# Causal multi-head attention block with LayerNorm and a quantised ternary layer

A Trainium2 kernel in raw Bass, and a series of changes to it. Each change is traced through the code, then its result is given.

The kernel normalises 2048 rows of 128 features, runs 16 causal heads in eight pairs, and in the last pair applies a second normalisation and a quantised ternary product. A pair has 40 units (a query block against a key tile) and 80 items (pieces of the row maximum). The tensor engine fills `max_ps`, `st_ps`, `o_ps` and the shared bank `misc`; the scalar engine takes exponentials into a ring of five `probs` buffers, gpsimd masks the diagonal tiles, and gpsimd and the vector engine add up the softmax sums. `EVENTS` and `LAST_EVENTS` place the projections, shifts, sums and outputs among the units, and `BEFORE` lists the prologue up to unit 7 of the first pair. Semaphore thresholds, most of them computed by `Pair.count`, order the buffers across the engines.

## The inputs

The reference program's inputs, by name, type and shape:

~~~text
L0_attn_x: float32 [1, 2048, 128]
L0_attn_Wq: float32 [128, 1024]
L0_attn_Wk: float32 [128, 1024]
L0_attn_Wv: float32 [128, 1024]
L0_attn_Wo: float32 [1024, 128]
L0_attn_bo: float32 [128]
L0_ffn_ternary_weight: int32 [128, 128]
L0_ffn_bias: float32 [128]
L0_ffn_act_scale: float32 []
~~~

## The kernel

This version passes the check below. Parts that the changes do not touch are left out, as marked.

~~~python
from contextlib import ExitStack
import numpy as np
import concourse.bass as bass
from concourse import mybir
F32 = mybir.dt.float32
F32R = mybir.dt.float32r
I32 = mybir.dt.int32
ALU = mybir.AluOpType
ACT = mybir.ActivationFunctionType
AX = mybir.AxisListType
P = 128
SEQ, DIM = 2048, 128
HEADS, HEAD = 16, 64
PAIRS = HEADS // 2
BLOCK = 512
BLOCKS = SEQ // BLOCK
TILES = SEQ // P
PER_BLOCK = BLOCK // P
UNITS = sum(PER_BLOCK * (b + 1) for b in range(BLOCKS))
ITEMS = 2 * UNITS
AHEAD = 44
RING = 5
FIRST = 8
SHARED = {2, 3}
SMALLEST_N = 256
MASKED = -1e30
LOWEST = -3e38
SCALE = 1.0 / 8.0
EPS = 1e-5
QB = 127.0
ROUND = 1.5 * 2.0 ** 23
HI, LO = 0, 1
A, B = 0, 1
UNIT = [(b, j) for b in range(BLOCKS) for j in range(PER_BLOCK * (b + 1))]
ITEM = [(b, h, r, ch) for b in range(BLOCKS) for h in (A, B) for r in range(PER_BLOCK) for ch in range(b + 1)]
UNIT0 = [UNIT.index((b, 0)) for b in range(BLOCKS)]
ITEM_END = [max(k for k, it in enumerate(ITEM) if it[0] == b) + 1 for b in range(BLOCKS)]
EVENTS = {
    2: ("sum", -1, 3), 5: ("out", -1, 3), 6: ("sum", 0, 0), 7: ("shift", 0, 2), 8: ("k", 1, 0),
    9: ("out", 0, 0), 10: ("q", 1, 0), 11: ("k", 1, 1), 13: ("q", 1, 1), 14: ("sum", 0, 1), 15: ("v", 1, 0),
    16: ("k", 1, 2), 17: ("out", 0, 1), 18: ("q", 1, 2), 19: ("shift", 0, 3), 20: ("v", 1, 1), 22: ("k", 1, 3),
    23: ("v", 1, 2), 24: ("q", 1, 3), 25: ("shift", 1, 0), 26: ("sum", 0, 2), 27: ("v", 1, 3), 28: ("v", 1, 4),
    29: ("out", 0, 2), 30: ("v", 1, 5), 31: ("shift", 1, 1), 32: ("v", 1, 6), 34: ("v", 1, 7),
}
LAST_EVENTS = {
    16: ("qturn", 0, 0), 18: ("prod", 0, 0), 25: ("qturn", 0, 1), 27: ("prod", 0, 1), 37: ("qturn", 0, 2),
    38: ("prod", 0, 2), 49: ("qturn", 0, 3), 50: ("prod", 0, 3),
}
PER_PAIR = {"k": BLOCKS, "q": BLOCKS, "v": TILES // 4, "shift": BLOCKS, "sum": BLOCKS, "out": BLOCKS,
            "qturn": 0, "prod": 0}
EVENT_KINDS = tuple(PER_PAIR)
BEFORE = [
    ("ln", 0), ("turn", 0), ("k", 0), ("ln", 1), ("end", "k", 0), ("q", 0), ("turn", 1), ("end", "q", 0),
    ("items", 0, 4), ("v", 0), ("items", 4, 8), ("shift", 0), ("v", 1), ("turn", 2), ("k", 1), ("end", "k", 1),
    ("turn", 3), ("q", 1), ("end", "q", 1), ("unit", 0), ("items", 8, 12), ("k", 2), ("items", 12, 16),
    ("end", "k", 2), ("unit", 1), ("q", 2), ("items", 16, 20), ("end", "q", 2), ("unit", 2), ("v", 2),
    ("items", 20, 24), ("shift", 1), ("v", 3), ("unit", 3), ("items", 24, 28), ("k", 3), ("items", 28, 32),
    ("end", "k", 3), ("q", 3), ("unit", 4), ("items", 32, 36), ("end", "q", 3), ("v", 4), ("items", 36, 40),
    ("unit", 5), ("v", 5), ("items", 40, 44), ("v", 6), ("items", 44, 48), ("unit", 6), ("v", 7),
    ("items", 48, 54), ("sum", 0), ("items", 54, 57), ("end", "sum", 0), ("unit", 7), ("items", 57, 60),
    ("shift", 2),
]
BESIDE = [e for e in BEFORE[:BEFORE.index(("unit", 1))] if e[0] == "q"]
POOL_HELPS = [e for e in BEFORE if e in [(kind, c) for kind in "kq" for c in range(2, BLOCKS)]]
class Pair:
    def __init__(self, off, i=None):
        self.off, self.i = off, i
    def __add__(self, n):
        return Pair(self.off + n, self.i)
    @property
    def parity(self):
        return self.off % 2
    @property
    def exists(self):
        return self.off >= 0 and (self.i is not None or self.off < PAIRS)
    @property
    def is_last(self):
        return self.i is None and self.off == PAIRS - 1
    @property
    def index(self):
        return self.off if self.i is None else self.i * 2 + self.off
    def count(self, per_pair, c):
        least = per_pair * self.off + c
        if self.i is None:
            return least if least > 0 else None
        assert least > 0, (per_pair, self.off, c)
        return self.i * (2 * per_pair) + least
def wait(eng, sem, value):
    if value is not None:
        eng.wait_ge(sem, value)
def at_step(pair, s):
    return (pair + 1, s - UNITS) if s >= UNITS else (pair, s)
def events_at(pair, s):
    now, u = at_step(pair, s)
    if u in EVENTS:
        kind, rel, arg = EVENTS[u]
        if (now + rel).exists and not (kind == "v" and (now + rel).parity):
            return [(kind, now + rel, arg)]
    if pair.is_last and s in LAST_EVENTS:
        kind, rel, arg = LAST_EVENTS[s]
        return [(kind, pair, arg)]
    return []
def items_at(pair, s):
    now, u = at_step(pair, s)
    found = []
    for k in (2 * u + AHEAD, 2 * u + AHEAD + 1):
        of, k = (now + 1, k - ITEMS) if k >= ITEMS else (now, k)
        if of.exists:
            found.append((of, k))
    return found
def first_column(b, j):
    return P * max(0, j - PER_BLOCK * b)
def build(nc, x, wq, wk, wv, wo, bo, tw, fbias, ascale, out):
    with ExitStack() as ctx:
        def sb(name, shape, dt=F32):
            return ctx.enter_context(nc.sbuf_tensor(name, shape, dt))
        def ps(name, shape):
            return ctx.enter_context(nc.psum_tensor(name, shape, F32))
        def sem(name):
            return ctx.enter_context(nc.semaphore(name))
# ... lines 121 to 205 left out
        ACC_POOL = [PER_BLOCK * (b + 1) - 1 if b else 0 for b in range(BLOCKS)]
        ACC_POOL0 = [sum(ACC_POOL[:b]) for b in range(BLOCKS)]
        ACC_POOL_PAIR = sum(ACC_POOL)
        QY_DMAS = 16 * (2 + 2 * PER_BLOCK)
        def is_shared(pair, b):
            return b in SHARED or (pair.is_last and b == BLOCKS - 1)
        def shared_count(pair, b, n):
            blocks = [c for c in sorted(SHARED) if c < b]
            return pair.count(sum(ACC_POOL[c] for c in SHARED), sum(ACC_POOL[c] for c in blocks) + n)
        def acc_ready(eng, pair, b):
            if is_shared(pair, b):
                wait(eng, acc_shared, shared_count(pair, b, ACC_POOL[b]))
            if b == 0:
                wait(eng, acc_dve, pair.count(PER_BLOCK, PER_BLOCK))
            else:
                wait(eng, acc_pool, pair.count(ACC_POOL_PAIR, ACC_POOL0[b] + ACC_POOL[b]))
        def wait_probs(eng, pair, u):
            b, j = UNIT[u]
            if j < PER_BLOCK * b:
                wait(eng, probs_done, pair.count(UNITS, u + 1))
            else:
                wait(eng, diagonal_done, pair.count(TILES, j + 1))
        def probs_summed(eng, pair, u):
            b, j = UNIT[u]
            if is_shared(pair, b):
                wait(eng, acc_shared, shared_count(pair, b, max(j, 1)))
            if b == 0:
                wait(eng, acc_dve, pair.count(PER_BLOCK, j + 1))
            else:
                wait(eng, acc_pool, pair.count(ACC_POOL_PAIR, ACC_POOL0[b] + max(j, 1)))
        def normalise(eng, ts):
            for t in ts:
                ins = eng.tensor_scalar(xn[:, t, :], x_sb[:, t, :], mean_var[:, t, 0:1], inv[:, t:t + 1],
                                        ALU.subtract, ALU.mult)
            return ins
        def lows(kind, pair, arg):
            at = slice(BLOCK * arg, BLOCK * (arg + 1))
            his = (kx if kind == "k" else qx)[pair.parity]
            to = ky[pair.parity] if kind == "k" else his
            a, b = (slice(0, HEAD), slice(HEAD, P)) if kind == "k" else (slice(HEAD, P), slice(0, HEAD))
            return ((to[A][a, at], his[A][0:HEAD, at].bitcast(F32), slice(0, HEAD)),
                    (to[B][b, at], his[B][HEAD:P, at].bitcast(F32), slice(HEAD, P)))
        def unit_before(pair, u, n):
            return (pair, u - n) if u >= n else (pair + -1, u - n + UNITS)
        def prev_event(pair, s):
            for t in range(s - 1, s - 1 - UNITS, -1):
                got = events_at(pair, t) if t >= 0 else events_at(pair + -1, t + UNITS)
                if got:
                    return got[0]
        def before_prev(n):
            beside = BEFORE[n] in BESIDE
            for e in reversed(BEFORE[:n]):
                if e[0] in EVENT_KINDS and (e in BESIDE) == beside:
                    return e[0], Pair(0), e[1]
        def bank(kind, pair, arg):
            first = pair.i is None and pair.off == 0
            return o_ps if first and (kind, arg) in BESIDE else misc
        def event_gone(pe, kind, pair, arg):
            if pair.i is None and pair.off == 0 and (kind, arg) in POOL_HELPS:
                pe.wait_ge(spare_full, POOL_HELPS.index((kind, arg)) + 1)
            else:
                wait(pe, drained[kind], pair.count(PER_PAIR[kind], arg + 1))
        block = ctx.enter_context(nc.Block())
        def all_steps(eng, step):
            with eng.Fori(0, PAIRS // 2 - 1) as i:
                for off in range(2):
                    for s in range(FIRST, FIRST + UNITS):
                        step(Pair(off, i), s)
            for s in range(FIRST, FIRST + UNITS):
                step(Pair(PAIRS - 2), s)
            for s in range(FIRST, max(LAST_EVENTS) + 2):
                step(Pair(PAIRS - 1), s)
        @block.sync
        def _(sp):
            def load_qkv(pair):
                for n, w in enumerate((wq, wk)):
                    sp.dma_start(w_raw[:, n, :], w.rearrange("k (n c) -> k n c", c=P)[:, pair.index, :]
                                 ).then_inc(wraw_in, 16)
                if not pair.parity:
                    couple = pair.off // 2 if pair.i is None else pair.i + pair.off // 2
                    sp.dma_start(w_raw[:, 2:4, :].rearrange("k n c -> k (n c)"),
                                 wv.rearrange("k (n c) -> k n c", c=2 * P)[:, couple, :]).then_inc(wraw_in, 16)
            def move_v(pair):
                wait(sp, values_done, pair.count(UNITS, UNIT0[BLOCKS - 1] + 1))
                sp.dma_start(v_sb[1][:, :, :], xn[:, :, :]).then_inc(v_moved, 16)
            def load_wo(pair):
                sp.dma_start(wo_sb[pair.parity][:, :], wo.rearrange("(n p) d -> p n d", p=P)[:, pair.index, :]
                             ).then_inc(wo_in[pair.parity], 16)
            def double_k(pair, c):
                wait(sp, hi_done["k"], pair.count(2 * BLOCKS, 2 * c + 2))
                at = slice(BLOCK * c, BLOCK * (c + 1))
                ka, kb = kx[pair.parity]
                sp.dma_start(ka[HEAD:P, at].bitcast(F32), ka[0:HEAD, at].bitcast(F32)).then_inc(k_twice[c], 16)
                sp.dma_start(kb[0:HEAD, at].bitcast(F32), kb[HEAD:P, at].bitcast(F32)).then_inc(k_twice[c], 16)
            def fill_qy(pair, b):
                wait(sp, scores_done, pair.count(UNITS, UNIT0[b - 1] if b >= 2 else (UNIT0 + [UNITS])[b + 3] - UNITS))
                if pair.i is None:
                    wait(sp, hi_done["q"], pair.count(2 * BLOCKS, 2 * b + 2))
                at = slice(BLOCK * b, BLOCK * (b + 1))
                (qa, qb), (ya, yb), rows = qx[pair.parity], qy[b % 2], shift[b % 2]
                sp.dma_start(ya[0:HEAD, :].bitcast(F32), qa[0:HEAD, at].bitcast(F32)).then_inc(qy_in[b % 2], 16)
                sp.dma_start(yb[HEAD:P, :].bitcast(F32), qb[HEAD:P, at].bitcast(F32)).then_inc(qy_in[b % 2], 16)
                wait(sp, drained["shift"], pair.count(BLOCKS, b + 1))
                for r in range(PER_BLOCK):
                    cols = slice(P * r, P * (r + 1))
# ... lines 311 to 315 left out
            for c in range(BLOCKS):
                ts = slice(PER_BLOCK * c, PER_BLOCK * (c + 1))
                sp.dma_start(x_sb[:, ts, :], x_dram[:, ts, :]).then_inc(x_in[c], 16)
                if c == 0:
                    load_qkv(Pair(0))
            sp.dma_start(bo_sb[:, :], bo.rearrange("(p o) -> p o", o=1)).then_inc(small_in, 16)
            sp.dma_start(fbias_sb[:, :], fbias.rearrange("(o d) -> o d", o=1).to_broadcast((P, DIM))).then_inc(small_in, 16)
            sp.dma_start(scale_sb[:, :], ascale.to_broadcast((P, 1))).then_inc(small_in, 16)
# ... lines 324 to 333 left out
            def step(pair, s):
                now, u = at_step(pair, s)
                for kind, of, arg in events_at(pair, s):
                    if kind == "prod":
                        sp.wait_ge(drained["prod"], arg + 1)
                        ts = slice(PER_BLOCK * arg, PER_BLOCK * (arg + 1))
                        sp.dma_start(out_dram[:, ts, :], xn[:, ts, :]).then_inc(out_done, 16)
# ... lines 341 to 356 left out
        def _(pe):
            def project(kind, pair, c):
                n = "qk".index(kind)
                at = slice(BLOCK * c, BLOCK * (c + 1))
                if c == 0:
                    wait(pe, w_done, pair.count(1, 1))
                to = bank(kind, pair, c)
                pe.matmul(to[:, :], w_split[:, HI, n, :], xT[HI][:, at], start=True, stop=False)
                pe.matmul(to[:, :], w_split[:, HI, n, :], xT[LO][:, at], start=False, stop=False)
                pe.matmul(to[:, :], w_split[:, LO, n, :], xT[HI][:, at], start=False, stop=True
                          ).then_inc(filled[kind], 1)
            def project_v(pair, n):
                if n == 0:
                    wait(pe, w_done, pair.count(1, 1))
                for half in range(2):
                    at = slice(P * (2 * n + half), P * (2 * n + half + 1))
                    to = misc[:, 2 * P * half:2 * P * (half + 1)]
                    w_hi2, w_lo2 = (w_split[:, part, 2:4, :].rearrange("p n c -> p (n c)") for part in (HI, LO))
                    pe.matmul(to, xT[HI][:, at], w_hi2, start=True, stop=False, skip_group_check=True)
                    pe.matmul(to, xT[HI][:, at], w_lo2, start=False, stop=False, skip_group_check=True)
                    mm = pe.matmul(to, xT[LO][:, at], w_hi2, start=False, stop=True, skip_group_check=True)
                mm.then_inc(filled["v"], 1)
            def event(kind, pair, arg, before):
                if before:
                    event_gone(pe, *before)
                if kind in ("k", "q"):
                    project(kind, pair, arg)
                elif kind == "v":
                    project_v(pair, arg)
                elif kind == "shift":
                    wait(pe, row_max_done, pair.count(BLOCKS, arg + 1))
                    pe.transpose(misc[0:2 * PER_BLOCK, 0:P], row_max[arg % 2][:, :], ident[:, :]
                                 ).then_inc(filled["shift"], 1)
                elif kind == "sum":
                    acc_ready(pe, pair, arg)
                    pe.matmul(misc[0:HEAD, :], ones[:, :], acc[arg % 2][:, A, :], start=True, stop=True)
                    pe.matmul(misc[HEAD:P, :], ones[:, :], acc[arg % 2][:, B, :], start=True, stop=True
                              ).then_inc(filled["sum"], 1)
                elif kind == "out" and pair.is_last:
                    pe.wait_ge(drained["out"], BLOCKS * (PAIRS - 2) + arg + 1)
                    for r in range(PER_BLOCK):
                        at = slice(P * r, P * (r + 1))
                        pe.matmul(misc[:, at], yT[:, BLOCK * arg:BLOCK * (arg + 1)][:, at], ident[:, :],
                                  start=True, stop=False, skip_group_check=True)
                        if r == 0:
                            pe.wait_ge(o_scaled, BLOCKS * (PAIRS - 1) + arg + 1)
                            if arg == 0:
                                wait(pe, wo_in[pair.parity], wo_loads(pair))
                        mm = pe.matmul(misc[:, at], o_norm[:, at], wo_sb[pair.parity][:, :], start=False, stop=True,
                                       skip_group_check=True)
                    mm.then_inc(filled["out"], 1)
                elif kind == "out":
                    wait(pe, o_scaled, pair.count(BLOCKS, arg + 1))
                    if arg == 0:
                        wait(pe, wo_in[pair.parity], wo_loads(pair))
                    pe.matmul(misc[:, :], wo_sb[pair.parity][:, :], o_norm[:, :], start=True, stop=True
                              ).then_inc(filled["out"], 1)
                elif kind == "qturn":
                    pe.wait_ge(quant_done, arg + 1)
                    for r in range(PER_BLOCK):
                        mm = pe.transpose(misc[:, P * r:P * (r + 1)], quant[:, P * r:P * (r + 1)], ident[:, :])
                    mm.then_inc(filled[kind], 1)
                elif kind == "prod":
                    pe.wait_ge(twt_done, 1)
                    for r in range(PER_BLOCK):
                        mm = pe.matmul(misc[:, P * r:P * (r + 1)], quantT[:, P * r:P * (r + 1)], twT[:, :],
                                       start=True, stop=True, skip_group_check=True)
                    mm.then_inc(filled[kind], 1)
            def wo_loads(pair):
                n = pair.off // 2 + 1
                return 16 * n if pair.i is None else pair.i * 16 + 16 * n
            def item(pair, k):
                b, h, r, ch = ITEM[k]
                if h == A and r == 0 and ch == 0:
                    wait(pe, drained["q"], pair.count(BLOCKS, b + 1))
                    wait(pe, k_twice[b], pair.count(32, 32))
                wait(pe, max_taken, pair.count(ITEMS, k - 1))
                w = BLOCK if ch < b else max(SMALLEST_N, P * (r + 1))
                pe.matmul(max_ps[k % 2][:, 0:w], qx[pair.parity][h][:, BLOCK * b + P * r:BLOCK * b + P * (r + 1)],
                          kx[pair.parity][h][:, BLOCK * ch:BLOCK * ch + w], start=True, stop=True
                          ).then_inc(max_made, 1)
            def scores(pair, u):
                b, j = UNIT[u]
                if j == 0:
                    wait(pe, drained["k"], pair.count(BLOCKS, b + 1))
                    wait(pe, qy_in[b % 2], pair.count(2 * QY_DMAS, (b // 2 + 1) * QY_DMAS))
                of, v = unit_before(pair, u, 2)
                wait(pe, probs_done, pair.count(UNITS, u - 1))
                c0 = min(first_column(b, j), BLOCK - SMALLEST_N)
                keys = slice(P * j, P * (j + 1))
                for h in (A, B):
                    to = st_ps[u % 2][:, h, :]
                    pe.matmul(to[:, c0:BLOCK], kx[pair.parity][h][:, keys],
                              qx[pair.parity][h][:, BLOCK * b + c0:BLOCK * (b + 1)],
                              start=True, stop=False, skip_group_check=True)
                    mm = pe.matmul(to[:, c0:BLOCK], ky[pair.parity][h][:, keys], qy[b % 2][h][:, c0:BLOCK],
                                   start=False, stop=True, skip_group_check=True)
                mm.then_inc(scores_done, 1)
            def values(pair, u):
                b, j = UNIT[u]
                if j == 0:
                    if not pair.parity:
                        wait(pe, drained["v"], pair.count(TILES // 4, PER_BLOCK // 2 * (b + 1)))
                    elif b == 0:
                        wait(pe, v_moved, pair.count(8, 8))
# ... lines 462 to 469 left out
                                   skip_group_check=True)
                mm.then_inc(values_done, 1)
            pe.wait_ge(consts, 1)
            for n, e in enumerate(BEFORE):
                if e[0] == "turn":
                    c = e[1]
                    pe.wait_ge(xn_done, c + 1)
                    for r in range(PER_BLOCK):
                        mm = pe.transpose(st_ps[c // 2][:, c % 2, P * r:P * (r + 1)], xn[:, PER_BLOCK * c + r, :],
                                          ident[:, :])
                    mm.then_inc(xt_turned, 1)
                elif e[0] == "items":
                    for k in range(e[1], e[2]):
                        item(Pair(0), k)
                elif e[0] == "unit":
                    if e[1] == 0:
                        pe.wait_ge(consts, 3)
                        pe.wait_ge(xlo_done, BLOCKS)
                    scores(Pair(0), e[1])
                    if e[1] == 1:
                        event_gone(pe, BESIDE[-1][0], Pair(0), BESIDE[-1][1])
                    if e[1]:
                        values(Pair(0), e[1] - 1)
                elif e[0] in EVENT_KINDS:
                    if e[0] in ("k", "q", "v"):
                        pe.wait_ge(xlo_done, e[1] + 1 if e[0] != "v" else e[1] // 2 + 1)
                    if e == ("sum", 0):
                        pe.wait_ge(dconsts, 1)
                    event(e[0], Pair(0), e[1], before_prev(n))
                if e == ("turn", BLOCKS - 1):
                    pe.wait_ge(tw_done, 1)
                    pe.wait_ge(max_taken, max([e[2] for e in BEFORE[:n] if e[0] == "items"]))
                    pe.transpose(max_ps[0][:, 0:P], tw_f[:, :], ident[:, :]).then_inc(twt_turned, 1)
                    pe.wait_ge(twt_done, 1)
            pe.wait_ge(consts, 4)
            def step(pair, s):
                now, u = at_step(pair, s)
                if now.exists:
                    scores(now, u)
                for of, k in items_at(pair, s):
                    item(of, k)
                of, v = unit_before(now, u, 1)
                if of.exists and (now.exists or u == 0):
                    values(of, v)
                for kind, of, arg in events_at(pair, s):
                    event(kind, of, arg, prev_event(pair, s))
            all_steps(pe, step)
        @block.scalar
        def _(act):
            def event(kind, pair, arg):
                at = slice(BLOCK * arg, BLOCK * (arg + 1))
                if kind in ("k", "q"):
                    wait(act, filled[kind], pair.count(BLOCKS, arg + 1))
                    to = (kx if kind == "k" else qx)[pair.parity]
                    x = bank(kind, pair, arg)
                    act.copy(to[A][0:HEAD, at], x[0:HEAD, :]).then_inc(hi_done[kind], 1)
                    act.copy(to[B][HEAD:P, at], x[HEAD:P, :]).then_inc(hi_done[kind], 1)
                elif kind == "v":
                    wait(act, filled["v"], pair.count(TILES // 4, arg + 1))
                    tiles = slice(2 * arg, 2 * arg + 2)
                    both = misc.rearrange("p (t n c) -> p t n c", t=2, n=2)
                    act.copy(v_sb[0][:, tiles, :], both[:, :, 0, :])
                    wait(act, v_moved, pair.count(8, 0))
                    act.copy(xn[:, tiles, :], both[:, :, 1, :]).then_inc(drained["v"], 1)
                elif kind == "shift":
                    wait(act, qy_in[arg % 2], pair.count(2 * QY_DMAS, (arg // 2) * QY_DMAS))
                    wait(act, filled["shift"], pair.count(BLOCKS, arg + 1))
                    act.mul(shift[arg % 2][:, :], misc[0:2 * PER_BLOCK, 0:P], -1.0).then_inc(drained["shift"], 1)
                elif kind == "qturn":
                    act.wait_ge(filled["qturn"], arg + 1)
                    act.copy(quantT[:, :], misc[:, :]).then_inc(drained["qturn"], 1)
            def take_root(ts, n):
                act.wait_ge(var_done, n)
                act.activation(root[:, ts], mean_var[:, ts, 1], ACT.Sqrt, bias=eps[:, :], scale=0.25
                               ).then_inc(root_done, 1)
            def exp(pair, u):
                b, j = UNIT[u]
                c0 = first_column(b, j)
                wait(act, scores_done, pair.count(UNITS, u + 1))
                wait(act, values_done, pair.count(UNITS, u + 1 - RING))
                of, v = unit_before(pair, u, RING)
                if of.exists:
                    probs_summed(act, of, v)
                act.activation(probs[u % RING][:, :, c0:BLOCK], st_ps[u % 2][:, :, c0:BLOCK], ACT.Exp,
                               scale=SCALE).then_inc(probs_done, 1)
            def copy_out(pair, b):
                wait(act, values_done, pair.count(UNITS, UNIT0[b] + PER_BLOCK * (b + 1)))
                wait(act, o_scaled, pair.count(BLOCKS, b))
                act.copy(o_raw[:, :], o_ps[:, :]).then_inc(o_copied, 1)
            def unit(now, u):
                for b in range(BLOCKS):
                    of = now if b < BLOCKS - 1 else now + -1
                    if u == (UNIT0[b] + PER_BLOCK * (b + 1) + 1) % UNITS and of.exists:
                        copy_out(of, b)
                if now.exists:
                    exp(now, u)
            act.wait_ge(dconsts, 1)
            act.activation(warm[:, :], eps[:, :], ACT.Sqrt)
            for e in BEFORE:
                if e[0] == "ln":
                    take_root(slice(PER_BLOCK, TILES) if e[1] else slice(0, PER_BLOCK), e[1] + 1)
                elif e[0] == "turn":
                    c = e[1]
                    act.wait_ge(xt_turned, c + 1)
                    act.copy(xT[HI][:, BLOCK * c:BLOCK * (c + 1)], st_ps[c // 2][:, c % 2, :]).then_inc(xhi_done, 1)
                elif e[0] == "unit":
                    unit(Pair(0), e[1])
                elif e[0] in EVENT_KINDS:
                    event(e[0], Pair(0), e[1])
                    if e in POOL_HELPS:
                        n = POOL_HELPS.index(e)
                        if n:
                            act.wait_ge(drained[POOL_HELPS[n - 1][0]], POOL_HELPS[n - 1][1] + 1)
                        act.copy(recip[:, :], bank(e[0], Pair(0), e[1])[:, :]).then_inc(spare_full, 1)
                if e == ("turn", 3):
                    act.wait_ge(twt_turned, 1)
                    act.copy(twT[:, :], max_ps[0][:, 0:P]).then_inc(twt_done, 1)
            def step(pair, s):
                now, u = at_step(pair, s)
                unit(now, u)
                if pair.is_last:
                    for kind, of, arg in events_at(pair, s - 2):
                        if kind == "out" and of.is_last:
                            take_root(slice(PER_BLOCK * arg, PER_BLOCK * (arg + 1)), 2 + arg + 1)
                for kind, of, arg in events_at(pair, s):
                    event(kind, of, arg)
            all_steps(act, step)
        @block.vector
        def _(dve):
            def event(kind, pair, arg):
                at = slice(BLOCK * arg, BLOCK * (arg + 1))
                if kind in ("k", "q"):
                    for h, (to, hi, rows) in enumerate(lows(kind, pair, arg)):
                        wait(dve, hi_done[kind], pair.count(2 * BLOCKS, 2 * arg + h + 1))
                        ins = dve.tensor_tensor(to, bank(kind, pair, arg)[rows, :], hi, ALU.subtract)
                    ins.then_inc(drained[kind], 1)
                elif kind == "out":
                    wait(dve, filled["out"], pair.count(BLOCKS, arg + 1))
                    if pair.is_last:
                        add_attention(arg)
                    elif pair.i is None and pair.off == PAIRS - 2:
                        dve.scalar_tensor_tensor(out=yT[:, at], in0=misc[:, :], scalar=bo_sb, in1=yT[:, at],
                                                 op0=ALU.add, op1=ALU.add).then_inc(drained["out"], 1)
                    else:
                        dve.tensor_tensor(yT[:, at], misc[:, :], yT[:, at], ALU.add).then_inc(drained["out"], 1)
                elif kind == "prod":
                    ts = slice(PER_BLOCK * arg, PER_BLOCK * (arg + 1))
                    dve.wait_ge(filled["prod"], arg + 1)
                    dve.tensor_tensor(xn[:, ts, :], misc.rearrange("p (t d) -> p t d", d=DIM), x_sb[:, ts, :],
                                      ALU.add).then_inc(drained["prod"], 1)
            def turn_sums(pair, b):
                wait(dve, filled["sum"], pair.count(BLOCKS, b + 1))
                dve.transpose(recip[:, :], misc[:, :]).then_inc(drained["sum"], 1)
            def invert_sums(pair, b):
                wait(dve, drained["sum"], pair.count(BLOCKS, b + 1))
                dve.reciprocal(rec[:, :], recip[:, 0:BLOCK:32]).then_inc(rec_done, 1)
            def spread_sums(pair, b):
                wait(dve, rec_done, pair.count(BLOCKS, b + 1))
                dve.transpose(recip[:, :], rec[:, :].rearrange("p (s o) -> p s o", o=1).to_broadcast(
                    (P, BLOCK // 32, 32))).then_inc(spread_done, 1)
            def divide(pair, b):
                wait(dve, spread_done, pair.count(BLOCKS, b + 1))
                wait(dve, o_copied, pair.count(BLOCKS, b + 1))
                wait(dve, filled["out"], pair.count(BLOCKS, b))
                dve.tensor_tensor(o_norm[:, :], o_raw[:, :], recip[:, :], ALU.mult).then_inc(o_scaled, 1)
            def item(pair, k):
                b, h, r, ch = ITEM[k]
                row = PER_BLOCK * h + r
                wait(dve, max_made, pair.count(ITEMS, k + 1))
                if ch < b:
                    dve.tensor_reduce(part_max[:, b, row, ch:ch + 1], max_ps[k % 2][:, :], AX.X, ALU.max
                                      ).then_inc(max_taken, 1)
                else:
                    wait(dve, max_taken, pair.count(ITEMS, k - 1))
                    if r:
                        dve.tensor_reduce(part_max[:, b, row, b:b + 1], max_ps[k % 2][:, 0:P * r], AX.X, ALU.max)
                    else:
                        dve.memset(carrier[:, :], 0.0)
                    dve.tensor_tensor_reduce(out=junk[row % 2][:, :], in0=max_ps[k % 2][:, P * r:P * (r + 1)],
                                             in1=mask_qk[:, :], scale=1.0, scalar=LOWEST, op0=ALU.add, op1=ALU.max,
                                             accum_out=part_max[:, b, row, b + 1:b + 2]).then_inc(max_taken, 1)
                if k + 1 == ITEM_END[b]:
                    wait(dve, max_taken, pair.count(ITEMS, k + 1))
                    wait(dve, filled["shift"], pair.count(BLOCKS, b - 1))
                    dve.tensor_reduce(row_max[b % 2][:, :], part_max[:, b, :, 0:b + 2], AX.X, ALU.max
                                      ).then_inc(row_max_done, 1)
            def add_up(pair, u):
                b, j = UNIT[u]
                c0 = first_column(b, j)
                wait_probs(dve, pair, u)
                if j == 0:
                    wait(dve, filled["sum"], pair.count(BLOCKS, -1))
                    dve.tensor_copy(acc[0][:, :, :], probs[u % RING][:, :, :]).then_inc(acc_dve, 1)
                else:
                    wait(dve, acc_dve, pair.count(PER_BLOCK, j))
                    dve.tensor_tensor(acc[0][:, :, c0:BLOCK], acc[0][:, :, c0:BLOCK], probs[u % RING][:, :, c0:BLOCK],
                                      ALU.add).then_inc(acc_dve, 1)
            def add_up_shared(pair, u):
                b, j = UNIT[u]
                if j == 0:
                    return
                c0 = first_column(b, j)
                to = acc[b % 2][:, B, :]
                wait_probs(dve, pair, u)
                if j == 1:
                    wait(dve, filled["sum"], pair.count(BLOCKS, b - 1))
                    dve.tensor_tensor(to, probs[(u - 1) % RING][:, B, :], probs[u % RING][:, B, :],
                                      ALU.add).then_inc(acc_shared, 1)
                else:
                    wait(dve, acc_shared, shared_count(pair, b, j - 1))
                    dve.tensor_tensor(to[:, c0:BLOCK], to[:, c0:BLOCK], probs[u % RING][:, B, c0:BLOCK],
                                      ALU.add).then_inc(acc_shared, 1)
            def split_weights(pair):
                wait(dve, wraw_in, pair.count(40, 40 if pair.parity else 48))
                wait(dve, filled["q"], pair.count(BLOCKS, 0))
                if not pair.parity:
                    wait(dve, filled["v"], pair.count(TILES // 4, 0))
                n = slice(0, 2) if pair.parity else slice(0, 4)
                dve.tensor_copy(w_split[:, HI, n, :], w_raw[:, n, :]).then_inc(w_hi, 1)
                wait(dve, w_hi, pair.count(1, 1))
                dve.tensor_tensor(w_split[:, LO, n, :], w_raw[:, n, :], w_split[:, HI, n, :].bitcast(F32),
                                  ALU.subtract).then_inc(w_done, 1)
            def unit(now, u):
                if now.exists and 1 <= u <= PER_BLOCK:
                    add_up(now, u - 1)
                of, v = unit_before(now, u, 1)
                if of.exists and is_shared(of, UNIT[v][0]):
                    add_up_shared(of, v)
                if u == FIRST - 1 and (now + 1).exists and now.exists:
                    split_weights(now + 1)
            steps = [0]
            def link(ins):
                steps[0] += 1
                ins.then_inc(chain, 1)
                dve.wait_ge(chain, steps[0])
            def measure(ts):
                for t in ts:
                    ins = dve.bn_stats(stats[:, t, :], x_sb[:, t, :])
                link(ins)
                for t in ts:
                    ins = dve.bn_aggr(mean_var[:, t, :], stats[:, t, :])
                ins.then_inc(var_done, 1)
            def invert_roots(tiles, n):
                ts = slice(tiles.start, tiles.stop)
                dve.wait_ge(var_done, n)
                dve.wait_ge(root_done, n)
                link(dve.reciprocal(inv[:, ts], root[:, ts]))
                link(dve.scalar_tensor_tensor(out=fix[:, ts], in0=mean_var[:, ts, 1], scalar=EPS, in1=inv[:, ts],
                                              op0=ALU.add, op1=ALU.mult))
                link(dve.scalar_tensor_tensor(out=fix[:, ts], in0=fix[:, ts], scalar=0.25, in1=root[:, ts],
                                              op0=ALU.mult, op1=ALU.add))
                link(dve.reciprocal(inv[:, ts], fix[:, ts]))
            def block_tiles(b):
                return range(PER_BLOCK * b, PER_BLOCK * (b + 1))
            def add_attention(b):
                ts = block_tiles(b)
                x2 = x_sb[:, ts.start:ts.stop, :]
                dve.tensor_tensor(x2, misc.rearrange("p (t d) -> p t d", d=DIM), x2, ALU.add
                                  ).then_inc(drained["out"], 1)
                dve.wait_ge(drained["out"], BLOCKS * (PAIRS - 1) + b + 1)
                measure(ts)
            def normalise_again(b):
                ts = block_tiles(b)
                dve.wait_ge(filled["qturn"], b) if b else None
                dve.memset(quant[:, :], 0.0)
                invert_roots(ts, 2 + b + 1)
                link(normalise(dve, ts))
# ... lines 737 to 822 left out
            def link(ins):
                did[0] += 1
                ins.then_inc(pool_chain, 1)
                pool.wait_ge(pool_chain, did[0])
# ... lines 827 to 839 left out
            def constant_rows(i):
                link(pool.memset(qy[i][A][HEAD:P, :].bitcast(F32), 0.0))
                link(pool.memset(qy[i][B][0:HEAD, :].bitcast(F32), 0.0))
                link(pool.memset(ky[i][A][HEAD:P, :].bitcast(F32), 1.0))
                pool.memset(ky[i][B][0:HEAD, :].bitcast(F32), 1.0).then_inc(consts, 1)
# ... lines 845 to 854 left out
            def mask_diagonal(pair, u):
                b, j = UNIT[u]
                if j < PER_BLOCK * b:
                    return
                tile = probs[u % RING][:, :, first_column(b, j):first_column(b, j) + P]
                wait(pool, probs_done, pair.count(UNITS, u + 1))
                wait(pool, diagonal_done, pair.count(TILES, j))
                pool.tensor_tensor(pool_carrier, eps, eps, ALU.add)
                pool.affine_select(out=tile, in_=tile, compare_op=ALU.is_ge, fill=0.0, base=0,
                                   pattern=[[0, 2], [1, P]], channel_multiplier=-1).then_inc(diagonal_done, 1)
            def add_up(pair, u):
                b, j = UNIT[u]
                if b == 0 or j == 0:
                    return
                c0 = first_column(b, j)
                n = ACC_POOL0[b] + j
                wait_probs(pool, pair, u)
                heads = slice(A, B) if is_shared(pair, b) else slice(A, B + 1)
                to = acc[b % 2][:, heads, :]
                if j == 1:
                    wait(pool, filled["sum"], pair.count(BLOCKS, b - 1))
                    pool.tensor_tensor(to, probs[(u - 1) % RING][:, heads, :], probs[u % RING][:, heads, :],
                                       ALU.add).then_inc(acc_pool, 1)
                else:
                    wait(pool, acc_pool, pair.count(ACC_POOL_PAIR, n - 1))
                    pool.tensor_tensor(to[:, :, c0:BLOCK], to[:, :, c0:BLOCK], probs[u % RING][:, heads, c0:BLOCK],
                                       ALU.add).then_inc(acc_pool, 1)
# ... lines 882 to 897 left out
            def step(pair, s):
                now, u = at_step(pair, s)
                if now.exists:
                    mask_diagonal(now, u)
                    add_up(now, u)
            all_steps(pool, step)
_INS = ["L0_attn_x", "L0_attn_Wq", "L0_attn_Wk", "L0_attn_Wv", "L0_attn_Wo", "L0_attn_bo",
        "L0_ffn_ternary_weight", "L0_ffn_bias", "L0_ffn_act_scale"]
def kernel(**inputs):
# ... lines 907 to 910 left out
    for name in _INS:
# ... lines 912 to 915 left out
        args.append(nc.dram_tensor(f"in_{name}", a.shape, mybir.dt.from_np(a.dtype), kind="ExternalInput").ap())
    args.append(nc.dram_tensor("out", (1, SEQ, DIM), F32, kind="ExternalOutput").ap())
# ... lines 918 to 920 left out
~~~

## The check

Each version is built for the chip and then run in the instruction-level simulator with its race detector on. The run must end, and the outputs must be finite and agree with the reference within bounds. A version can fail by a data race (a PSUM bank conflict among them), a semaphore race, a deadlock, NaN or inf, wrong values, a read of memory that it has not written, or a refusal by the build. The simulator fills memory that was never written with NaN and refuses most reads of bytes that still belong to an earlier tile.

## Change 1, to the kernel above

~~~diff
--- before.py
+++ after.py
@@ -60,6 +60,7 @@
     ("items", 48, 54), ("sum", 0), ("items", 54, 57), ("end", "sum", 0), ("unit", 7), ("items", 57, 60),
     ("shift", 2),
 ]
+EARLY_ITEMS = [k for e in BEFORE[:BEFORE.index(("unit", 0))] if e[0] == "items" for k in range(e[1], e[2])]
 BESIDE = [e for e in BEFORE[:BEFORE.index(("unit", 1))] if e[0] == "q"]
 POOL_HELPS = [e for e in BEFORE if e in [(kind, c) for kind in "kq" for c in range(2, BLOCKS)]]
 class Pair:
@@ -260,6 +261,10 @@
         def bank(kind, pair, arg):
             first = pair.i is None and pair.off == 0
             return o_ps if first and (kind, arg) in BESIDE else misc
+        def item_bank(pair, k):
+            if pair.i is None and pair.off == 0 and k in EARLY_ITEMS:
+                return (max_ps[0], max_ps[1], st_ps[0][:, 0, :], st_ps[0][:, 1, :])[k % 4], 4
+            return max_ps[k % 2], 2
         def event_gone(pe, kind, pair, arg):
             if pair.i is None and pair.off == 0 and (kind, arg) in POOL_HELPS:
                 pe.wait_ge(spare_full, POOL_HELPS.index((kind, arg)) + 1)
@@ -430,9 +435,10 @@
                 if h == A and r == 0 and ch == 0:
                     wait(pe, drained["q"], pair.count(BLOCKS, b + 1))
                     wait(pe, k_twice[b], pair.count(32, 32))
-                wait(pe, max_taken, pair.count(ITEMS, k - 1))
+                to, ago = item_bank(pair, k)
+                wait(pe, max_taken, pair.count(ITEMS, k + 1 - ago))
                 w = BLOCK if ch < b else max(SMALLEST_N, P * (r + 1))
-                pe.matmul(max_ps[k % 2][:, 0:w], qx[pair.parity][h][:, BLOCK * b + P * r:BLOCK * b + P * (r + 1)],
+                pe.matmul(to[:, 0:w], qx[pair.parity][h][:, BLOCK * b + P * r:BLOCK * b + P * (r + 1)],
                           kx[pair.parity][h][:, BLOCK * ch:BLOCK * ch + w], start=True, stop=True
                           ).then_inc(max_made, 1)
             def scores(pair, u):
@@ -479,12 +485,14 @@
                                           ident[:, :])
                     mm.then_inc(xt_turned, 1)
                 elif e[0] == "items":
+                    pe.wait_ge(xlo_done, 2)
                     for k in range(e[1], e[2]):
                         item(Pair(0), k)
                 elif e[0] == "unit":
                     if e[1] == 0:
                         pe.wait_ge(consts, 3)
                         pe.wait_ge(xlo_done, BLOCKS)
+                        pe.wait_ge(max_taken, len(EARLY_ITEMS))
                     scores(Pair(0), e[1])
                     if e[1] == 1:
                         event_gone(pe, BESIDE[-1][0], Pair(0), BESIDE[-1][1])
@@ -636,16 +644,17 @@
                 b, h, r, ch = ITEM[k]
                 row = PER_BLOCK * h + r
                 wait(dve, max_made, pair.count(ITEMS, k + 1))
+                logits, ago = item_bank(pair, k)
                 if ch < b:
-                    dve.tensor_reduce(part_max[:, b, row, ch:ch + 1], max_ps[k % 2][:, :], AX.X, ALU.max
+                    dve.tensor_reduce(part_max[:, b, row, ch:ch + 1], logits[:, :], AX.X, ALU.max
                                       ).then_inc(max_taken, 1)
                 else:
                     wait(dve, max_taken, pair.count(ITEMS, k - 1))
                     if r:
-                        dve.tensor_reduce(part_max[:, b, row, b:b + 1], max_ps[k % 2][:, 0:P * r], AX.X, ALU.max)
+                        dve.tensor_reduce(part_max[:, b, row, b:b + 1], logits[:, 0:P * r], AX.X, ALU.max)
                     else:
                         dve.memset(carrier[:, :], 0.0)
-                    dve.tensor_tensor_reduce(out=junk[row % 2][:, :], in0=max_ps[k % 2][:, P * r:P * (r + 1)],
+                    dve.tensor_tensor_reduce(out=junk[row % 2][:, :], in0=logits[:, P * r:P * (r + 1)],
                                              in1=mask_qk[:, :], scale=1.0, scalar=LOWEST, op0=ALU.add, op1=ALU.max,
                                              accum_out=part_max[:, b, row, b + 1:b + 2]).then_inc(max_taken, 1)
                 if k + 1 == ITEM_END[b]:
~~~

The change lets the eight items before unit 0 rotate over four banks, the two of `max_ps` and the two halves of `st_ps[0]`, with waits on `xlo_done` and `max_taken`. Two things are to be checked: whether `xlo_done` at 2 implies that all reads of the transposes in `st_ps[0]` have finished, and whether the `max_taken` waits keep later matmuls off a bank until its item is read.

The `turn` entries write `st_ps[c // 2][:, c % 2, :]`, so blocks 0 and 1 fill the two halves of `st_ps[0]`. The scalar engine copies each half to `xT[HI]`, and `xT[LO]` holds what that copy leaves of it. `project` reads both parts of block c on the strength of `xlo_done` at c + 1, so that count follows both parts and the reads that made them. At 2 both halves are free. `("turn", 1)` stands ahead of item 0 in `BEFORE`.

`EARLY_ITEMS` is 0 to 7, and both engines call `item_bank` with the same pair and `k`, so write and read name one bank. Item 4 waits for `max_taken` at 4 + 1 - 4 = 1 and item 7 for 4: the item four earlier has been read.

The transpose of `tw_f` into `max_ps[0]` waits for 8. Unit 0, whose scores overwrite `st_ps[0]`, waits for `len(EARLY_ITEMS)` = 8. Items 8 and 9 return to `max_ps` with waits of 7 and 8, past items 4 and 5, the last early items there. Every bank is read before its next write.

Verdict: it passes the check.

Result: the version passed the check.

## Change 2, to the kernel above

~~~diff
--- before.py
+++ after.py
@@ -589,7 +589,7 @@
                 unit(now, u)
                 if pair.is_last:
                     for kind, of, arg in events_at(pair, s - 2):
-                        if kind == "out" and of.is_last:
+                        if kind == "yturn":
                             take_root(slice(PER_BLOCK * arg, PER_BLOCK * (arg + 1)), 2 + arg + 1)
                 for kind, of, arg in events_at(pair, s):
                     event(kind, of, arg)
@@ -599,19 +599,23 @@
             def event(kind, pair, arg):
                 at = slice(BLOCK * arg, BLOCK * (arg + 1))
                 if kind in ("k", "q"):
-                    for h, (to, hi, rows) in enumerate(lows(kind, pair, arg)):
-                        wait(dve, hi_done[kind], pair.count(2 * BLOCKS, 2 * arg + h + 1))
-                        ins = dve.tensor_tensor(to, bank(kind, pair, arg)[rows, :], hi, ALU.subtract)
-                    ins.then_inc(drained[kind], 1)
+                    wait(dve, hi_done[kind], pair.count(2 * BLOCKS, 2 * arg + 1))
+                    his = (kx if kind == "k" else qx)[pair.parity]
+                    to = ky[pair.parity] if kind == "k" else his
+                    a, b = (slice(0, HEAD), slice(HEAD, P)) if kind == "k" else (slice(HEAD, P), slice(0, HEAD))
+                    dve.tensor_tensor(to[A][a, at], misc[0:HEAD, :], his[A][0:HEAD, at].bitcast(F32), ALU.subtract)
+                    wait(dve, hi_done[kind], pair.count(2 * BLOCKS, 2 * arg + 2))
+                    dve.tensor_tensor(to[B][b, at], misc[HEAD:P, :], his[B][HEAD:P, at].bitcast(F32), ALU.subtract
+                                      ).then_inc(drained[kind], 1)
                 elif kind == "out":
                     wait(dve, filled["out"], pair.count(BLOCKS, arg + 1))
                     if pair.is_last:
-                        add_attention(arg)
-                    elif pair.i is None and pair.off == PAIRS - 2:
-                        dve.scalar_tensor_tensor(out=yT[:, at], in0=misc[:, :], scalar=bo_sb, in1=yT[:, at],
+                        dve.scalar_tensor_tensor(out=yT[:, at], in0=misc[:, :], scalar=bo_sb[:, :], in1=yT[:, at],
                                                  op0=ALU.add, op1=ALU.add).then_inc(drained["out"], 1)
                     else:
                         dve.tensor_tensor(yT[:, at], misc[:, :], yT[:, at], ALU.add).then_inc(drained["out"], 1)
+                elif kind == "yturn":
+                    add_attention(arg)
                 elif kind == "prod":
                     ts = slice(PER_BLOCK * arg, PER_BLOCK * (arg + 1))
                     dve.wait_ge(filled["prod"], arg + 1)
@@ -656,7 +660,7 @@
             def add_up(pair, u):
                 b, j = UNIT[u]
                 c0 = first_column(b, j)
-                wait_probs(dve, pair, u)
+                wait(dve, probs_done, pair.count(UNITS, u + 1))
                 if j == 0:
                     wait(dve, filled["sum"], pair.count(BLOCKS, -1))
                     dve.tensor_copy(acc[0][:, :, :], probs[u % RING][:, :, :]).then_inc(acc_dve, 1)
~~~

The change reads `misc` in the `k` and `q` subtractions, moves `add_attention` and `take_root` to `yturn`, adds the bias in the last pair's `out`, and makes the vector `add_up` wait on `probs_done`. Two things are to be checked: whether `add_up` reads `probs` only after `mask_diagonal` has finished with it, and whether a `yturn` event reaches `add_attention` for each block.

In block 0 `PER_BLOCK * b` is 0, so `mask_diagonal` handles all four units. For unit 0 gpsimd waits for `probs_done` at 1, rewrites columns 0 to 127 of both heads of `probs[0]` with `affine_select`, and raises `diagonal_done` to 1. The vector `add_up` copies `probs[u % RING][:, :, :]`, which includes those columns. The removed `wait_probs` waited for `diagonal_done` at 1; the new line waits for `probs_done` at 1. The `filled["sum"]` wait has count -1 in pair 0 and is not issued. One increment from `exp` thus releases both the masking write and the copy, and nothing orders them. On a chip too the sums can take unmasked probabilities.

Neither `EVENTS` nor `LAST_EVENTS` holds a `yturn`, so the new branch never reaches `add_attention`. `var_done` stays at 2 while `invert_roots` needs 3.

That stop lies in the last pair, and the copy belongs to the first unit of pair 0. The first two `q` subtractions of pair 0 read `misc` where `project` wrote `o_ps`, which only spoils values compared at the end. The data race is met first.

Verdict: it fails with a data race.

Result: the version failed with a data race.

~~~text
RaceCondition: Single-core race (core 0)
READ(probs_0) without proper synchronization with prior op WRITE(probs_0) which is Pool instruction #31, but this READ is only synchronized with Pool instructions through #24.
Prior Instruction I-7636 :  PL TensorScalarAffineSelect out=[dt.float32@probs_0_set:[[1024, 128], [512, 2], [1, 128]]] in=[R[Pool_zero], dt.float32@probs_0_set:[[1024, 128], [512, 2], [1, 128]]] base=0 pattern=[[0, 2], [1, 128]] channel_multiplier=-1 compare_op=AluOpType.is_ge fill_value=nan  update:S[diagonal_done]++1
Current Instruction I-5271 : DVE TensorCopy wait:S[probs_done]>=1 out=[dt.float32@acc_0_set:[[1024, 128], [1, 1024]]] in=[dt.float32@probs_0_set:[[1024, 128], [1, 1024]]]  update:S[acc_dve]++1
~~~

## Change 3, on top of change 1

~~~diff
--- before.py
+++ after.py
@@ -651,10 +651,10 @@
                 else:
                     wait(dve, max_taken, pair.count(ITEMS, k - 1))
                     if r:
-                        dve.tensor_reduce(part_max[:, b, row, b:b + 1], logits[:, 0:P * r], AX.X, ALU.max)
+                        dve.tensor_reduce(part_max[:, b, row, b:b + 1], max_ps[k % 2][:, 0:P * r], AX.X, ALU.max)
                     else:
                         dve.memset(carrier[:, :], 0.0)
-                    dve.tensor_tensor_reduce(out=junk[row % 2][:, :], in0=logits[:, P * r:P * (r + 1)],
+                    dve.tensor_tensor_reduce(out=junk[row % 2][:, :], in0=max_ps[k % 2][:, P * r:P * (r + 1)],
                                              in1=mask_qk[:, :], scale=1.0, scalar=LOWEST, op0=ALU.add, op1=ALU.max,
                                              accum_out=part_max[:, b, row, b + 1:b + 2]).then_inc(max_taken, 1)
                 if k + 1 == ITEM_END[b]:
~~~

The change makes the diagonal branch of the vector engine's `item` read `max_ps[k % 2]` in both reductions, while the other branch keeps `logits` and the matmul keeps the bank from `item_bank`. Two things are to be checked: whether `max_ps[k % 2]` is the bank that the matmul filled for every diagonal `k`, and whether the `max_taken` waits order each bank's next write after these reads.

In the version it starts from, `item_bank` spreads items 0 to 7 by `k % 4` over `max_ps[0]`, `max_ps[1]` and the two halves of `st_ps[0]`. All eight belong to block 0 with `ch` = 0, so all take the diagonal branch. Item 2 has `r` = 2: its matmul writes `st_ps[0][:, 0, :]`, and both reductions now read `max_ps[0]`. There item 0 wrote `w` = max(256, 128) = 256 columns. The `tensor_reduce` takes columns 0 to 255, which are item 0's logits. The `tensor_tensor_reduce` takes columns 256 to 383, which nothing has written.

Item 4 writes `max_ps[0]` after `max_taken` at 1, which stands for item 0. The read of item 2 raises it to 3, so this wait does not cover that read, and a race is open too. Item 4 stands behind item 3 and `("v", 0)` on the tensor engine, and it also fills only columns 0 to 255.

The read of item 2 therefore meets unwritten columns whatever that order. A chip would take the row maximum from whatever PSUM held.

Verdict: it reads memory that it has not written, or goes out of bounds.

Result: the version read memory that it had not written, or went out of bounds.

~~~text
RuntimeError: Attempt to read data for psum tensor max_0 (id: 3) accessed memory that's uninitialized
~~~
